# A change to a kernel

A Trainium2 kernel in raw Bass. Each change is traced through the code before it is run; then its result is given, and at the end why.

## The inputs

From the reference program:

~~~python
kernel_name = 'mk_sandwich_d2_jaxref_r4_b7c72c'
~~~

The reference program's inputs, by name, type and shape:

~~~text
L0_attn_x: float32 [8, 512, 512]
L0_ffn_factors: float32 [8, 512, 512]
L0_ffn_bias: float32 [512]
L1_attn_norm_scale: float32 [512]
L1_attn_split_scale: float32 [512]
L1_attn_Wq: float32 [512, 512]
L1_attn_Wk: float32 [128, 512]
L1_attn_Wv: float32 [128, 512]
L1_attn_Wo: float32 [512, 512]
L1_ffn_gate_w: float32 [1408, 512]
L1_ffn_up_w: float32 [1408, 512]
L1_ffn_down_w: float32 [512, 1408]
L1_ffn_gate_s: float32 [1408]
L1_ffn_up_s: float32 [1408]
L1_ffn_down_s: float32 [512]
~~~

## The kernel

This version passes the check below. Parts that the changes do not touch are left out, as marked.

~~~python
from contextlib import ExitStack
import concourse.bass as bass
from concourse import mybir
P = 128
B = 8
N = 512
T = N // P
HEADS = 8
GROUPS = 2
DH = 64
HPG = HEADS // GROUPS
INTER = 1408
# ... lines 13 to 23 left out
def tile_of(t, i):
    if isinstance(i, int):
        return t[:, i, :]
    return t[:, bass.ds(i, 1), :].rearrange("p a n -> p (a n)")
def rows_of(dram, b):
    if isinstance(b, int):
        return dram[b, :, :].rearrange("(t p) n -> p t n", p=P)
    return dram[bass.ds(b, 1), :, :].rearrange("a (t p) n -> p (a t) n", p=P)
def blocks_of(row):
    return row.rearrange("p (t c) -> p t c", t=T)
def products(nc, out, pairs):
    for n, (lhsT, rhs) in enumerate(pairs):
        last = nc.tensor.matmul(out, lhsT, rhs, start=(n == 0), stop=(n == len(pairs) - 1))
    return last
def wait_alone(eng, s, sem, value):
    eng.wait_ge(sem, value)
    if not isinstance(value, int):
# ... lines 41 to 67 left out
class FirstNorm:
    def __init__(self, nc, s, stack, name):
        def sb(what, shape):
            return stack.enter_context(nc.sbuf_tensor(f"{name}_{what}", shape, F32, side="right"))
        def sem(what):
            return s.stack.enter_context(nc.semaphore(f"{name}_{what}"))
# ... lines 74 to 89 left out
def attention_and_map(nc, s, resident, x_in, xt_in, factors, bias, x_out, attention_buffers, following):
    if True:
        def sb(name, shape, dt=F32):
            return resident.enter_context(nc.sbuf_tensor(name, shape, dt))
        def sem(name):
            return s.stack.enter_context(nc.semaphore("a0_" + name))
# ... lines 96 to 98 left out
        prob = sb("prob", [P, T, N])
# ... lines 100 to 128 left out
        ptl = [sb(f"ptl{p}", [P, T, N], F32R) for p in range(2)]
# ... lines 130 to 132 left out
        m_xn = [x_scaled, prob]
        m_xth, m_xtl = [xh[1], xth0], [xl[1], xtl0]
        mixed = xt
        score = [s.banks.enter_context(nc.psum_tensor(f"score{i}", [P, N], F32)) for i in range(2)]
        turned = [s.banks.enter_context(nc.psum_tensor(f"turned{i}", [P, N], F32)) for i in range(2)]
        context = [s.banks.enter_context(nc.psum_tensor(f"context{i}", [P, N], F32)) for i in range(T)]
        s.score, s.turned, s.output, s.side = score, turned, context[:2], context[2:]
# ... lines 140 to 151 left out
        turn_ready, hi_ready, lo_ready = sem("turn_ready"), sem("hi_ready"), sem("lo_ready")
# ... lines 153 to 156 left out
        m_turned, mix = score, [turned[0], turned[1], context[0], context[1]]
        def map_sem(name):
            return s.stack.enter_context(nc.semaphore("f0_" + name))
# ... lines 160 to 162 left out
        m_xn_ready, m_turn_ready, m_hi_ready, m_lo_ready = (
            map_sem("xn_ready"), map_sem("turn_ready"), map_sem("hi_ready"), map_sem("lo_ready"))
        mix_ready, mixed_ready, m_own_obn, m_ostats, m_opool, m_oscales = (
            map_sem("mix_ready"), map_sem("mixed_ready"), map_sem("own_obn"), map_sem("ostats"), map_sem("opool"),
# ... lines 167 to 170 left out
        s.first_map.mix_ready, s.first_map.mixed_ready, s.first_map.lo_ready = mix_ready, mixed_ready, m_lo_ready
        s.first_map.turn_ready, s.first_map.weights = m_turn_ready, weights
        s.first_map.ctx_normed, s.first_map.added = ctx_normed, m_added
        g, rest = s.g, s.first_map
# ... lines 175 to 178 left out
        def _(sp):
# ... lines 180 to 217 left out
            rest.store_last = store_last
        @block.gpsimd
        def _(pool):
# ... lines 221 to 231 left out
            def scaled_x(b, tiles):
                if b == 0:
                    pool.wait_ge(*((first_scaled, 1) if tiles[0] == 0 else (scales, 1)))
                elif tiles[0] == 0:
# ... lines 236 to 241 left out
            def probabilities(b, p, t):
                pool.wait_ge(inv_ready, b * T + t + 1)
                nc.gpsimd.tensor_scalar(prob[:, t, :], prob[:, t, :], inv_sum[:, p * T + t:p * T + t + 1],
# ... lines 245 to 282 left out
            def body(b, p, first, last):
# ... lines 284 to 297 left out
                elif not first:
# ... lines 299 to 304 left out
                elif not last:
# ... lines 306 to 309 left out
                elif not last:
# ... lines 311 to 342 left out
            rest.pool_body, rest.pool_end, rest.add = map_body, map_end, map_add
        @block.scalar
        def _(act):
# ... lines 346 to 354 left out
            def copy_upper(b, t):
                act.wait_ge(scored, b * T + t + 1)
                nc.scalar.copy(upper[t][:, :], score[t % 2][:, (t + 1) * P:]).then_inc(copied, 1)
            def exp(b, p, t):
# ... lines 359 to 361 left out
                nc.scalar.activation(prob[:, t, :], score[t % 2][:, :], ACT.Exp,
# ... lines 363 to 370 left out
            def hi_of_prob(b, p, g):
                act.wait_ge(turn_ready, b * T + g + 1)
                nc.scalar.copy(pth[p][:, :, block_at(g)], blocks_of(turned[g % 2][:, :])).then_inc(hi_ready, 1)
            def norm(b, t):
# ... lines 375 to 377 left out
                elif b * T + t >= 4:
# ... lines 379 to 391 left out
            def map_hi(b, p, t):
# ... lines 393 to 397 left out
                nc.scalar.copy(m_xth[p][:, :, block_at(t)], blocks_of(m_turned[t % 2][:, :])).then_inc(m_hi_ready, 1)
# ... lines 399 to 409 left out
            def body(b, p, first, last):
# ... lines 411 to 431 left out
                elif first:
# ... lines 433 to 438 left out
                elif first:
# ... lines 440 to 445 left out
                elif first:
# ... lines 447 to 453 left out
                elif not first:
# ... lines 455 to 475 left out
            def query_weights_hi(k):
# ... lines 477 to 479 left out
                nc.scalar.activation(g.wqh[:, k, :], s.prob[:, k, :], ACT.Identity,
# ... lines 481 to 500 left out
            rest.norm = map_norm
        @block.vector
        def _(dve):
            def tile_stats(b, t):
                if b == 0:
                    dve.wait_ge(first_x_loaded[t], 16)
                elif t == 0:
# ... lines 508 to 533 left out
            def maximum(b, p, t):
# ... lines 535 to 537 left out
                nc.vector.reduce_max(neg_max[:, p * T + t:p * T + t + 1], score[t % 2][:, :], AX,
# ... lines 539 to 543 left out
            def lo_of_prob(b, p, g):
                dve.wait_ge(hi_ready, b * T + g + 1)
                nc.vector.tensor_tensor(ptl[p][:, :, block_at(g)], blocks_of(turned[g % 2][:, :]),
                                        pth[p][:, :, block_at(g)].bitcast(F32), ALU.subtract).then_inc(lo_ready, 1)
# ... lines 548 to 576 left out
            def map_lo(b, p, t):
                dve.wait_ge(m_hi_ready, b * T + t + 1)
                nc.vector.tensor_tensor(m_xtl[p][:, :, block_at(t)], blocks_of(m_turned[t % 2][:, :]),
                                        m_xth[p][:, :, block_at(t)].bitcast(F32), ALU.subtract).then_inc(m_lo_ready, 1)
            def mixed_of(b, t):
# ... lines 582 to 586 left out
                nc.vector.scalar_tensor_tensor(out=mixed[:, t, :], in0=mix[t][:, :], scalar=RANK ** -0.5,
                                               in1=bias_rows[:, :], op0=ALU.mult, op1=ALU.add).then_inc(mixed_ready, 1)
            def map_tile_output_stats(b, t):
                dve.wait_ge(mixed_ready, b * T + t + 1)
# ... lines 591 to 606 left out
            def body(b, p, first, last):
# ... lines 608 to 627 left out
                elif not first:
# ... lines 629 to 658 left out
                elif first:
# ... lines 660 to 697 left out
            def query_weights_lo(k):
# ... lines 699 to 701 left out
                nc.vector.scalar_tensor_tensor(out=g.wql[:, k, :], in0=s.prob[:, k, :], scalar=s.feature[:, 3, k:k + 1],
# ... lines 703 to 749 left out
            rest.mixed_of, rest.tile_output_stats, rest.output_stats = mixed_of, map_tile_output_stats, map_output_stats
        @block.tensor
        def _(pe):
            def scores(b, p, t, first):
# ... lines 754 to 760 left out
                for r in range(t):
                    nc.tensor.transpose(score[t % 2][:, block_at(r)], upper[r][:, block_at(t - r - 1)],
                                        s.identity[:, :])
                for k in range(T):
                    if first and t == 0:
                        pe.wait_ge(xl_ready, k + 1)
                    for l, r in ((xh, xh), (xl, xh), (xh, xl)):
                        own = nc.tensor.matmul(score[t % 2][:, t * P:], l[p][:, k, block_at(t)], r[p][:, k, t * P:],
# ... lines 769 to 771 left out
            def turn(b, p, g, first):
                pe.wait_ge(prob_ready, b * T + g + 1)
                if not (first and g < 2):
                    pe.wait_ge(lo_ready, b * T + g - 1)
                for k in range(T):
                    last = nc.tensor.transpose(turned[g % 2][:, block_at(k)], prob[:, g, block_at(k)], s.identity[:, :])
                last.then_inc(turn_ready, 1)
            def contexts(b, p, t):
                if t == 0:
                    pe.wait_ge(xtl_ready, (b + 1) * T)
                    pe.wait_ge(lo_ready, (b + 1) * T)
                if b > 0:
                    pe.wait_ge(ctx_normed, (b - 1) * T + t + 1)
                products(nc, context[t][:, :],
                         [(l[p][:, k, block_at(t)], r[p][:, k, :])
                          for k in range(T) for l, r in ((xth, pth), (xtl, pth), (xth, ptl))]).then_inc(ctx_ready, 1)
# ... lines 788 to 808 left out
            def map_turn(b, p, t):
# ... lines 810 to 814 left out
                for k in range(T):
                    last = nc.tensor.transpose(m_turned[t % 2][:, block_at(k)], m_xn[p][:, t, block_at(k)],
                                               s.identity[:, :])
                last.then_inc(m_turn_ready, 1)
            def mixes(b, p, t):
# ... lines 820 to 825 left out
                if b > 0:
                    pe.wait_ge(mixed_ready, (b - 1) * T + t + 1)
# ... lines 828 to 843 left out
            rest.mixes = mixes
def prepare(nc, s):
    s.identity = s.stack.enter_context(nc.sbuf_tensor("identity", [P, P], F32))
# ... lines 847 to 851 left out
    with nc.Block() as block:
        @block.gpsimd
        def _(pool):
# ... lines 855 to 857 left out
            nc.gpsimd.memset(s.identity[:, :], 0.0).then_inc(zeroed, 1)
            pool.wait_ge(zeroed, 1)
            nc.gpsimd.affine_select(out=s.identity[:, :], in_=s.identity[:, :], compare_op=ALU.not_equal,
                                    fill=1.0, base=0, pattern=[[-1, P]], channel_multiplier=1)
HALF = (slice(0, DH), slice(DH, P))
UNITS = HEADS * T
# ... lines 864 to 883 stand in the diff
LOW_WEIGHTS = (14, 16, 18, 20, 22, 24)
INNER_FROM = 26
TILES_AHEAD = 2
assert max(LOW_WEIGHTS) < INNER_FROM
OUTPUT_WEIGHTS = (14, 16, 18, 20)
def side_schedule():
    shares, end = [], {}
    waiting = [(name, 1 if name[0] == "h" or name == "v" else 3 * T) for name in NAMES]
    at = room = 0
    for u in range(UNITS):
        shares.append([])
        room = min(room, 0) + (SHARE_BESIDE_OUT if (u - OUT_LAG) % T < 2 else SHARE if u < 6 * T else SHARE_AT_END)
        while waiting and room >= 0.5:
# ... lines 897 to 903 stand in the diff
                break
            step = min(count - at, max(1, int(room / cost + 0.5)))
            shares[u].append((name, at, at + step, at + step == count))
            room -= step * cost
            at += step
            if at == count:
                end[name] = u
                waiting.pop(0)
                at = 0
# ... lines 913 to 919 stand in the diff
ADD = [at + 1 for at in NORM]
# ... lines 921 to 937 stand in the diff
    return [name for name in NAMES if END[name] + min(lag, LAG.get(name, lag)) == u
            and side_runs(name, first, last, drain)]
def side_runs(name, first, last, drain):
    if name[0] == "w":
        return not first
    return not drain and (not last or name in IN_LAST)
BY_MAP = sum(MAP_PIECES)
def first_piece(b):
    return BY_MAP + sum(len(steps) for steps in STEP_PIECES[:b])
# ... lines 947 to 960 left out
def attention_fetch(nc, s, stack, norm_scale, split_scale, wq_t, wk_t, wv_t, wo_t, x_in):
    def sb(name, shape):
        return stack.enter_context(nc.sbuf_tensor("g_" + name, shape, F32, side="right"))
    s.prob = sb("prob", [P, T, N])
# ... lines 965 to 967 left out
    s.raw_k, s.raw_v = blocks_of(s.out_sum[:, 0, :]), blocks_of(s.out_sum[:, 1, :])
    s.piece_loaded = [s.stack.enter_context(nc.semaphore(f"f1_piece_loaded{i}")) for i in range(T + 2)]
    s.piece_read, s.lo_step, s.lo_turned = [
        s.stack.enter_context(nc.semaphore("f1_" + name)) for name in ("piece_read", "lo_step", "lo_turned")]
    s.w_loaded = s.stack.enter_context(nc.semaphore("a1_w_loaded"))
    s.x_first_loaded = s.stack.enter_context(nc.semaphore("a1_x_first_loaded"))
    def fetch(sp, when):
        if when == "start":
            for dst, src in ((s.prob[:, :, :], wq_t), (s.total[:, :, :], wo_t),
                             (blocks_of(s.out_sum[:, 0, :]), wk_t), (blocks_of(s.out_sum[:, 1, :]), wv_t)):
# ... lines 978 to 983 left out
def attention_tensors(nc, s, stack):
    def sb(name, shape, dt=F32):
        return stack.enter_context(nc.sbuf_tensor("g_" + name, shape, dt))
# ... lines 987 to 997 left out
    g.q = sb("q", [P, HEADS, N], F32R)
    g.pth, g.ptl = sb("pth", [P, 2, T, N], F32R), sb("ptl", [P, 2, T, N], F32R)
    g.woh, g.wol = sb("woh", [P, T, N], F32R), sb("wol", [P, T, N], F32R)
    g.v_lo_part = sb("v_lo_part", [DH, 2, N])
    g.v_turned = sb("v_turned", [P, N])
# ... lines 1003 to 1011 left out
    def sem(name):
        return s.stack.enter_context(nc.semaphore("a1_" + name))
# ... lines 1014 to 1017 left out
def grouped_attention(nc, s, x_in, x_out, gated, norm_in):
    if True:
        def sem(name):
            return s.stack.enter_context(nc.semaphore("a1_" + name))
        own, rest = s.g, s.first_map
        wqh, wql, wkh, wkl, wvh, wvl = own.wqh, own.wql, own.wkh, own.wkl, own.wvh, own.wvl
        woh, wol, hth, htl, res, h, q = own.woh, own.wol, own.hth, own.htl, own.res, own.h, own.q
        kh, kl, v, pth, ptl, oh, ol = own.kh, own.kl, own.v, own.pth, own.ptl, own.oh, own.ol
        v_lo_part, xn, v_turned = own.v_lo_part, own.xn, own.v_turned
        x, prob, total, out_sum, feature = s.x_pair, s.prob, s.total, s.out_sum, s.feature
        bn, mv = norm_in.bn, norm_in.mv
        lo_row = h[0:1, 0, 0:P]
        var, power, exponents = own.var, own.power, own.exponents
# ... lines 1031 to 1038 stand in the diff
        own_bn, stats, pool_step, scales = norm_in.own_bn, norm_in.stats, sem("pool_step"), sem("scales")
        h_ready, kept_ready, exponents_set = sem("h_ready"), sem("kept_ready"), sem("exponents_set")
        side_ready, side_hi, side_free = sem("side_ready"), sem("side_hi"), sem("side_free")
        scored, max_ready, exp_ready = sem("scored"), sem("max_ready"), sem("exp_ready")
        inv_ready, prob_ready = sem("inv_ready"), sem("prob_ready")
        turn_ready, hi_ready, lo_ready = sem("turn_ready"), sem("hi_ready"), sem("lo_ready")
        out_ready, part_ready, sum_ready = sem("out_ready"), sem("part_ready"), sem("sum_ready")
        oh_ready, ol_ready, k_repeated = sem("oh_ready"), sem("ol_ready"), sem("k_repeated")
        xn_ready, total_ready = sem("xn_ready"), sem("total_ready")
        ostats, opool, oscales = sem("ostats"), sem("opool"), sem("oscales")
        normed_ready, added = sem("normed_ready"), sem("added")
        last_added = sem("last_added")
        block = s.block
# ... lines 1052 to 1058 stand in the diff
                if isinstance(b, int) and b == B - 1:
                    sp.wait_ge(last_added, T)
                else:
                    sp.wait_ge(added, (b + 2) * T)
                sp.dma_start(rows_of(x_out, b), res[:, :, :]).then_inc(stored, 16)
            def body(b, p, first, last):
                def load_x(b, p):
# ... lines 1066 to 1078 left out
                if first:
                    repeat_k(-1, 1)
                    rest.store_last()
# ... lines 1082 to 1086 left out
                if last:
                    sp.wait_ge(s.lo_step, 1)
                    sp.dma_start(lo_row, s.lo_column).then_inc(s.lo_turned, 16)
                    sp.wait_ge(side_ready, side_use(b, "q3") + 1)
# ... lines 1091 to 1093 left out
                else:
                    n, end = first_piece(b), first_piece(b + 1)
                    sp.wait_ge(side_ready, side_use(b, "h3") + 1)
# ... lines 1097 to 1099 left out
                    for at in range(n + 2, end):
# ... lines 1101 to 1104 left out
            def repeat_k(b, p):
                sp.wait_ge(side_free, side_use(b, "k") + 1)
# ... lines 1107 to 1114 left out
            sp.wait_ge(scored, B * UNITS)
            gated.load_weights(sp, 2)
            sp.wait_ge(out_ready, B * HEADS - 1)
            gated.load_weights(sp, 3)
            sp.wait_ge(out_ready, B * HEADS)
            gated.load_weights(sp, 4)
            gated.load_weights(sp, 5)
            sp.wait_ge(side_ready, side_use(B, "wo3") + 1)
# ... lines 1123 to 1132 left out
        def _(pool):
# ... lines 1134 to 1136 left out
            def scales_of(b, p, part):
                at = b * 6
                if part == 0:
                    if not is_first(b):
                        pool.wait_ge(h_ready, b * T)
                        pool.wait_ge(kept_ready, b)
                        if not isinstance(b, int):
# ... lines 1144 to 1155 left out
                elif part == 1:
# ... lines 1157 to 1172 left out
            def normalise(g, u):
                wait_alone(pool, s, inv_ready, g + 1)
                at = u % 4
                nc.gpsimd.tensor_scalar(prob[:, at, :], prob[:, at, :], inv_sum[:, at:at + 1],
# ... lines 1177 to 1201 left out
            rest.pool_body(B - 2)
# ... lines 1203 to 1206 left out
            rest.pool_body(B - 1)
            rest.pool_end()
# ... lines 1209 to 1212 left out
            def step(b, p, u, first, last, drain):
                if u > 0 or not first:
                    if not drain or u == 0:
                        normalise(b * UNITS + u - 1, u + 3)
                if first and u - 1 in LAST_MAP:
                    rest.add(B - 1, LAST_MAP.index(u - 1))
                if first and u - 1 in OUTPUT_WEIGHTS:
                    output_weights_lo(OUTPUT_WEIGHTS.index(u - 1))
                for m, at in enumerate(CONVERT):
                    if at + 1 == u and not drain:
                        lo_of_output(b, m)
                    if at + 1 - UNITS == u and not first:
                        lo_of_output(b - 1, m)
                if u in RESIDUAL and not first:
                    residual(b - 1, 1 - p, RESIDUAL.index(u))
# ... lines 1228 to 1230 left out
                if u in ADD and not first and not drain:
                    add(b - 1, ADD.index(u))
                if not last and not drain:
                    if first and u in FIRST_SCALES:
                        scales_of(1, 1, FIRST_SCALES.index(u))
# ... lines 1236 to 1241 left out
            def body(b, p, first, last):
                for u in range(UNITS):
# ... lines 1244 to 1250 left out
            pool.wait_ge(out_ready, B * HEADS)
# ... lines 1252 to 1259 left out
        def _(act):
# ... lines 1261 to 1270 left out
            def hi_of(b, p, name):
                act.wait_ge(side_ready, side_use(b, name) + 1)
                src = side[side_at(b, name)]
                if name[0] == "h":
                    t = int(name[1])
                    last = nc.scalar.copy(hth[:, :, t * P:(t + 1) * P], blocks_of(src[:, :]))
                elif name[0] == "q":
# ... lines 1278 to 1280 left out
                elif name == "k":
                    for g in range(GROUPS):
                        last = nc.scalar.copy(kh[HALF[g], 1 - p, g, :], src[HALF[g], :])
                elif name == "vt":
                    last = nc.scalar.copy(v_turned[:, :], src[:, :])
# ... lines 1286 to 1289 left out
            def exp(g, u, first):
# ... lines 1291 to 1294 left out
                nc.scalar.activation(prob[:, at, :], score[u % 2][:, :], ACT.Exp, bias=neg_max[:, at:at + 1],
                                     scale=1.0, accum_out=row_sum[:, at:at + 1]).then_inc(exp_ready, 1)
            def v_lo_of(head, hd):
                act.wait_ge(out_ready, head + 1)
                nc.scalar.copy(v_lo_part[:, hd % 2, :], output[HALF[1], :]).then_inc(part_ready, 1)
            def output_weights_hi(k):
                if k == 0:
                    act.wait_ge(rest.mix_ready, B * T)
# ... lines 1303 to 1310 left out
            act.wait_ge(rest.weights, 2)
# ... lines 1312 to 1317 left out
            rest.norm(B - 2, 0)
            hi_of(-1, 1, "h2")
            rest.norm(B - 2, 1)
            hi_of(-1, 1, "h3")
            rest.norm(B - 2, 2)
            rest.norm(B - 2, 3)
            act.wait_ge(rest.turn_ready, B * T)
            hi_of(-1, 1, "k")
            act.wait_ge(rest.mix_ready, (B - 1) * T)
            hi_of(-1, 1, "q0")
            hi_of(-1, 1, "vt")
            def step(b, p, u, first, last, drain):
                g = b * UNITS + u
                turn_u = u - TURN_LAG
                if not (first and turn_u < 0) and not (drain and turn_u >= 0):
                    if turn_u % T == 0 and not (first and turn_u < 2 * T):
                        act.wait_ge(out_ready, b * HEADS + turn_u // T - 1)
# ... lines 1335 to 1341 stand in the diff
                if not drain:
                    exp(g, u, first)
                if first and u in LAST_MAP:
                    rest.norm(B - 1, LAST_MAP.index(u))
                if first and u in OUTPUT_WEIGHTS:
                    output_weights_hi(OUTPUT_WEIGHTS.index(u))
                done = u - OUT_LAG - 1
                if done % T == 0 and not (first and done < 0) and not (drain and done >= 0):
                    v_lo_of(b * HEADS + done // T, done // T)
                if u in NORM and not first:
                    norm(b - 1, NORM.index(u))
                if u in H and not drain:
                    h_of(b + 1, 1 - p, H.index(u))
                if last and not drain and u in HIGH_WEIGHTS:
                    gated.high_part(act, HIGH_WEIGHTS.index(u) // 3, HIGH_WEIGHTS.index(u) % 3)
            def body(b, p, first, last):
                for u in range(UNITS):
# ... lines 1359 to 1381 left out
        def _(dve):
# ... lines 1383 to 1399 left out
            def lo_of(b, p, name, part=None):
                dve.wait_ge(side_hi, side_split(b, name))
                if name == "vt":
                    dve.wait_ge(side_free, side_use(b, name))
                    dve.sem_inc(side_free, 1)
                    return
                src = side[side_at(b, name)]
                if name[0] == "h":
                    cols = slice(int(name[1]) * P, (int(name[1]) + 1) * P)
                    last = nc.vector.tensor_tensor(htl[:, :, cols], blocks_of(src[:, :]),
                                                   hth[:, :, cols].bitcast(F32), ALU.subtract)
                elif name[0] == "q":
                    m = int(name[1])
                    for e, half in (enumerate(HALF) if part is None else [(part, HALF[part])]):
                        last = nc.vector.tensor_tensor(q[HALF[1 - e], 2 * m + e, :], src[half, :],
                                                       q[half, 2 * m + e, :].bitcast(F32), ALU.subtract)
                elif name == "k":
                    for g in range(GROUPS):
                        last = nc.vector.tensor_tensor(kl[HALF[g], 1 - p, g, :], src[HALF[g], :],
                                                       kh[HALF[g], 1 - p, g, :].bitcast(F32), ALU.subtract)
                else:
                    last = nc.vector.tensor_tensor(v[:, p, :, :, DH:],
                                                   src[:, :].rearrange("p (t g d) -> p t g d", t=T, g=GROUPS),
                                                   v[:, p, :, :, 0:DH].bitcast(F32), ALU.subtract)
                if part != 0:
                    last.then_inc(side_free, 1)
            def total_of(b, use, t):
                dve.wait_ge(side_ready, use + 1)
                dve.wait_ge(xn_ready, b * T + t + 1)
                dve.wait_ge(added, b * T + t + 1)
                nc.vector.scalar_tensor_tensor(out=total[:, t, :], in0=mixed_bank(b, use)[:, :],
                                               scalar=kept[:, b % 2, 1, t:t + 1], in1=xn[:, t % 2, :],
                                               op0=ALU.add, op1=ALU.add).then_inc(side_free, 1)
                dve.wait_ge(side_free, use + 1)
# ... lines 1434 to 1439 left out
            def sum_of(b, hd):
                dve.wait_ge(part_ready, b * HEADS + hd + 1)
# ... lines 1442 to 1444 left out
                nc.vector.tensor_tensor(out_sum[HALF[hd % 2], m % T, :], output[HALF[0], :],
                                        v_lo_part[:, hd % 2, :], ALU.add).then_inc(sum_ready, 1)
            def hi_of_output(b, m):
                dve.wait_ge(sum_ready, b * HEADS + 2 * m + 2)
# ... lines 1449 to 1451 left out
            def mixed_of(t):
                rest.mixed_of(B - 1, t)
                rest.tile_output_stats(B - 1, t)
# ... lines 1455 to 1465 left out
            lo_of(-1, 1, "h0")
            lo_of(-1, 1, "h1")
            mixed_of(0)
            lo_of(-1, 1, "h2")
            lo_of(-1, 1, "h3")
            mixed_of(1)
            mixed_of(2)
            lo_of(-1, 1, "k")
            lo_of(-1, 1, "q0")
            lo_of(-1, 1, "vt")
            mixed_of(3)
            rest.output_stats(B - 1)
            def step(b, p, u, first, last, drain):
                g = b * UNITS + u
                if not drain:
                    dve.wait_ge(scored, g + 1)
                    at = u % 4
                    nc.vector.reduce_max(neg_max[:, at:at + 1], score[u % 2][:, :], AX,
                                         negate=True).then_inc(max_ready, 1)
                if (u > 0 or not first) and (not drain or u == 0):
                    at = (u - 1) % 4
                    dve.wait_ge(exp_ready, g)
                    nc.vector.reciprocal(inv_sum[:, at:at + 1], row_sum[:, at:at + 1]).then_inc(inv_ready, 1)
                for name in side_done(u, first, last, drain, 2):
                    if name in SPLIT:
                        lo_of(b, p, name, 0 if name == "q0" else None)
                if u == END["q0"] + 3 and side_runs("q0", first, last, drain):
                    lo_of(b, p, "q0", 1)
                turn_u = u - TURN_LAG
                if not (first and turn_u < 0) and not (drain and turn_u >= 0):
# ... lines 1496 to 1502 stand in the diff
                        total_of(b - 1, side_use(b, name), int(name[2]))
                done = u - SUM_LAG
                if done % T == 0 and not (first and done < 0) and not (drain and done >= 0):
                    hd = done // T
                    sum_of(b, hd)
                for m, at in enumerate(CONVERT):
                    if at == u and not drain:
                        hi_of_output(b, m)
                    if at - UNITS == u and not first:
                        hi_of_output(b - 1, m)
                if not last and not drain and u in STEP_PIECES[b]:
                    read_piece(nc, s, dve, first_piece(b) + STEP_PIECES[b].index(u))
                if last and not drain and u == LOW_COLUMN:
                    low_column()
                if last and not drain and u == LOW_COUNT:
                    low_count()
                if last and not drain and u in LOW_WEIGHTS:
                    gated.low_part(dve, LOW_WEIGHTS.index(u) // 3, LOW_WEIGHTS.index(u) % 3)
                for t in range(T):
                    if first and u == FIRST_STATS[t]:
                        stats_of(1, 1, t)
                    if u == STATS[t] and b < B - 1:
                        stats_of(b + 2, p, t)
            def body(b, p, first, last):
                for u in range(UNITS):
# ... lines 1528 to 1532 left out
            def last_total(t):
                total_of(B - 1, side_use(B, f"wo{t}"), t)
# ... lines 1535 to 1550 left out
            add_last(1)
            gated.hidden_of(dve, 0, 0, 2, True)
            add_last(2)
            add_last(3)
            gated.hi_of_hidden(dve, 0, 0, 2, True)
            gated.hidden_of(dve, 0, 0, 3, True)
            gated.hi_of_hidden(dve, 0, 0, 3, True)
# ... lines 1558 to 1591 stand in the diff
                    pe.wait_ge(ol_ready, (b + 1) * T)
                    if b == 1:
                        pe.wait_ge(own.wo_lo, T)
                for m in range(start, end):
                    k, n = m // 3, m % 3
                    if name in ("k", "vt"):
                        wh, wl = (wkh, wkl) if name == "k" else (wvh, wvl)
                        pairs = split(wh[:, k, :], wl[:, k, :], hth[:, k, :], htl[:, k, :])
                    else:
                        cols = slice(int(name[-1]) * P, (int(name[-1]) + 1) * P)
                        pairs = (split(wqh[:, k, cols], wql[:, k, cols], hth[:, k, :], htl[:, k, :])
                                 if name[0] == "q" else
                                 split(oh[:, k, cols], ol[:, k, cols], woh[:, k, :], wol[:, k, :]))
# ... lines 1605 to 1608 left out
            def last_mix(t):
                rest.mixes(B - 1, (B - 1) % 2, t)
            gated.pe_counts(pe)
            pe.wait_ge(rest.ctx_normed, B * T)
# ... lines 1613 to 1621 left out
            pe.wait_ge(own.wq_lo, T)
            side_share(-1, "q0", 0, 3 * T, True)
            side_share(-1, "vt", 0, 3 * T, True)
            last_mix(3)
            pe.wait_ge(rest.lo_ready, B * T)
            def step(b, p, u, first, last, drain):
                g = b * UNITS + u
# ... lines 1629 to 1641 stand in the diff
                    hd, row = u // T, u % T
                    if u == 0:
                        pe.wait_ge(side_free, side_use(b - 1, "q0") + 1)
                        pe.wait_ge(k_repeated, (b + 1) * 64)
                    elif u % (2 * T) == 0:
                        pe.wait_ge(side_free, side_use(b, f"q{u // (2 * T)}") + 1)
                    if not (first and u < 2):
                        pe.wait_ge(exp_ready, g - 1)
                    lhsT = q[:, hd, row * P:(row + 1) * P]
                    products(nc, score[u % 2][:, :], [(lhsT, kh[:, p, hd // HPG, :]), (lhsT, kl[:, p, hd // HPG, :])]
                             ).then_inc(scored, 1)
                out_u = u - OUT_LAG
                if out_u % T < 2 and not (first and out_u < 0) and not (drain and out_u >= 0):
                    hd = out_u // T
                    if out_u % T == 0:
                        pe.wait_ge(lo_ready, (b * HEADS + hd + 1) * T)
                        if not (first and hd == 0):
                            pe.wait_ge(sum_ready, b * HEADS + hd)
                    for t in (out_u % T * 2, out_u % T * 2 + 1):
                        lhsT = v[:, p if out_u >= 0 else 1 - p, t, hd % HEADS // HPG, :]
                        nc.tensor.matmul(output[:, :], lhsT, pth[:, hd % 2, t, :],
                                         start=(t == 0), stop=False)
                        mm = nc.tensor.matmul(output[:, :], lhsT, ptl[:, hd % 2, t, :], start=False,
                                              stop=(t == T - 1))
                    if t == T - 1:
                        mm.then_inc(out_ready, 1)
                if not drain:
                    for name, start, end, done in side_works(u, first, last, drain):
                        side_share(b, name, start, end, done)
            def body(b, p, first, last):
                for u in range(UNITS):
                    step(b, p, u, first, last, False)
            def last_steps(with_lo):
                halves = (range(0, 2), range(2, 4))
                for u in range(INNER_FROM, UNITS):
                    step(B - 1, (B - 1) % 2, u, False, True, False)
                    if u == INNER_FROM:
                        pe.wait_ge(side_free, side_use(B, "wo0") - 1)
                        gated.weights_of(pe, 0, with_lo)
                    if u == INNER_FROM + 2:
                        pe.wait_ge(side_free, side_use(B, "wo0"))
                    if u < INNER_FROM + 4:
                        gated.inner_part(pe, 0, 0, (u - INNER_FROM) // 2, halves[(u - INNER_FROM) % 2], with_lo)
                step(B, 0, 0, False, True, True)
                step(B, 0, 1, False, True, True)
                gated.weights_of(pe, 1, with_lo)
                pe.wait_ge(exp_ready, B * UNITS - 1)
                gated.inner_part(pe, 0, 1, 0, range(T), with_lo)
                step(B, 0, 2, False, True, True)
                pe.wait_ge(exp_ready, B * UNITS)
                gated.inner_part(pe, 0, 1, 1, halves[0], with_lo)
                step(B, 0, 3, False, True, True)
                gated.inner_part(pe, 0, 1, 1, halves[1], with_lo)
                step(B, 0, 5, False, True, True)
                step(B, 0, 6, False, True, True)
                gated.weights_of(pe, 2, with_lo)
                gated.inner_of(pe, 0, 0, 2, with_lo)
                for t in range(T):
                    side_share(B, f"wo{t}", 0, 3 * T, True)
# ... lines 1701 to 1707 stand in the diff
            for b in range(B - 1):
                body(b, b % 2, b == 0, False)
            for u in range(INNER_FROM):
                step(B - 1, (B - 1) % 2, u, False, True, False)
# ... lines 1712 to 1720 stand in the diff
def pair_at(p, i):
    return (p * INNER_PAIRS + T // 2 + i) % 2 * 2
def parts_done(i):
    return 3 * (i + 1) if i < TILES_AHEAD else 3 * TILES_AHEAD + i - TILES_AHEAD + 1
class Gated:
    def __init__(self, nc, s, stack, weights, gate_s, up_s, down_s, x_in, out, norm_in):
        self.nc, self.s, self.x_in, self.out, self.weights = nc, s, x_in, out, weights
        self.scale_in = (gate_s, up_s, down_s)
        g = s.g
        def sem(name):
            return s.stack.enter_context(nc.semaphore("f1_" + name))
        with ExitStack() as places:
            self.raw = self.tensors(nc, places, "raw_", F32).w
        own = self.tensors(nc, stack, "f_", F32R)
        w, xn_first, xn_second = own.w, own.xn_first, own.xn_second
        self.hidden, self.hh, self.hl, self.silu, self.y = own.hidden, own.hh, own.hl, own.silu, own.y
        self.obn, self.omv, self.ove, self.ors, self.oshift = own.obn, own.omv, own.ove, own.ors, own.oshift
        self.down_scale = own.down_scale
# ... lines 1739 to 1747 stand in the diff
        self.raw_loaded = [sem(f"raw_loaded{i}") for i in range(4)]
        self.x_loaded = [sem(f"x_loaded{p}") for p in range(2)]
        self.scale_loaded, self.wh_ready, self.wl_ready, self.stored = (
            sem("scale_loaded"), sem("wh_ready"), sem("wl_ready"), sem("stored"))
        self.xn_ready, self.turn_ready, self.th_ready, self.tl_ready = (
            sem("xn_ready"), sem("turn_ready"), sem("th_ready"), sem("tl_ready"))
# ... lines 1754 to 1759 left out
    def tensors(self, nc, stack, prefix, kind):
        def sb(name, shape, dt=F32):
            return stack.enter_context(nc.sbuf_tensor(prefix + name, shape, dt))
# ... lines 1763 to 1817 left out
        at = (i + p) % 2
# ... lines 1819 to 1860 left out
    def silu_of(self, act, b, p, i, first):
# ... lines 1862 to 1864 left out
        self.nc.scalar.activation(self.silu[:, (i + p) % 2, :], self.inner[pair_at(p, i)][:, :], ACT.Silu,
# ... lines 1866 to 1872 left out
    def hi_of_xt(self, act, b, p, t):
# ... lines 1874 to 1876 left out
        self.nc.scalar.copy(self.xth[:, :, t * P:(t + 1) * P],
                            blocks_of(self.inner[turn_bank(p, t)][:, :])).then_inc(self.th_ready, 1)
# ... lines 1879 to 1915 left out
    def hidden_of(self, dve, b, p, i, first):
# ... lines 1917 to 1920 left out
        at = (i + p) % 2
        self.nc.vector.scalar_tensor_tensor(out=self.hidden[:, at, :], in0=self.inner[pair_at(p, i) + 1][:, :],
# ... lines 1923 to 1925 left out
        at = (i + p) % 2
# ... lines 1927 to 1941 left out
    def lo_of_xt(self, dve, b, p, t):
        dve.wait_ge(self.th_ready, b * T + t + 1)
        cols = slice(t * P, (t + 1) * P)
        self.nc.vector.tensor_tensor(self.xtl[:, :, cols], blocks_of(self.inner[turn_bank(p, t)][:, :]),
                                     self.xth[:, :, cols].bitcast(F32), ALU.subtract).then_inc(self.tl_ready, 1)
    def y_of(self, dve, b, t):
        dve.wait_ge(self.down_used, (b + 1) * IT)
        dve.wait_ge(self.added, b * T + t + 1)
        self.nc.vector.tensor_tensor(self.y[:, t, :], self.down[t][:, :], self.down_scale[:, :],
# ... lines 1951 to 1993 left out
    def turn(self, pe, b, p, t):
        pe.wait_ge(self.xn_ready, b * T + t + 1)
        pe.wait_ge(self.hidden_ready, b * IT - 1 + t // 2)
        for k in range(T):
            cols = slice(k * P, (k + 1) * P)
            last = self.nc.tensor.transpose(self.inner[turn_bank(p, t)][:, cols], self.xn[t][:, cols],
                                            self.s.identity[:, :])
        last.then_inc(self.turn_ready, 1)
    def inner_part(self, pe, p, i, j, blocks, with_lo):
        w = self.w[i]
        for k in blocks:
            cols = slice(k * P, (k + 1) * P)
            pairs = [(w[:, 0, j, cols], self.xth[:, k, :]), (w[:, 0, j, cols], self.xtl[:, k, :])]
            if with_lo:
                pairs.append((w[:, 1, j, cols], self.xth[:, k, :]))
            for n, (lhsT, rhs) in enumerate(pairs):
                last = self.nc.tensor.matmul(self.inner[pair_at(p, i) + j][:, :], lhsT, rhs,
# ... lines 2011 to 2022 left out
    def down_of(self, pe, b, p, i, with_lo, bank_free=None):
# ... lines 2024 to 2026 left out
        at = (i + p) % 2
        for t in range(T):
            if bank_free is not None:
                pe.wait_ge(*bank_free[t])
            cols = slice(t * P, (t + 1) * P)
            hh, hl, wh, wl = self.hh[:, at, cols], self.hl[:, at, cols], self.w[i][:, 0, 2, :], self.w[i][:, 1, 2, :]
            halves = ((hh, wh), (hl, wh), (hh, wl)) if with_lo else ((hh, wh), (hl, wh))
            for n, (l, r) in enumerate(halves):
                last = self.nc.tensor.matmul(self.down[t][:, :], l, r, start=(i == 0 and n == 0),
# ... lines 2036 to 2056 left out
def four_blocks(nc, x_in, xt_in, factors, bias, norm_scale, split_scale, wq_t, wk_t, wv_t, wo_t,
# ... lines 2058 to 2060 left out
    with ExitStack() as stack:
# ... lines 2062 to 2066 left out
        with ExitStack() as tensors, ExitStack() as started, ExitStack() as banks, nc.Block() as s.block:
            s.banks = banks
            def attention_buffers():
# ... lines 2070 to 2073 left out
                s.x_pair = stack.enter_context(nc.sbuf_tensor("x_pair", [P, 2, T, N], F32, side="right"))
# ... lines 2075 to 2108 left out
~~~

## The check

Each version is built for the chip and then run in the instruction-level simulator with its race detector on. The run must end, and the outputs must be finite and agree with the reference within bounds. A version can fail by a data race, a semaphore race, a deadlock, NaN or inf, wrong values, a read of memory that it has not written, or a refusal by the build. The simulator fills memory that was never written with NaN and refuses most reads of bytes that still belong to an earlier tile. The race detector takes semaphore waits and drains, with what follows from them, as order. Queue order serves between TensorE's matmuls and transposes, except in the row-tile case below; on another engine it does not order a compute instruction's write after an earlier compute instruction's read, whatever the distance. It also counts as data races, when nothing orders them, two engines on one PSUM bank and 32-partition quadrant, reads included; two matmuls from different row tiles of one tiling mode into one bank and quadrant; and two Pool instructions in which different Q7 cores both read or both write the same 16 partitions, the cores being counted from each operand's start partition. A wait on an engine's compute instruction covers its earlier compute instructions. Most reads of SBUF or PSUM bytes last written under another tensor's name are refused, padding included.

## Change 1, to the kernel above

~~~diff
--- before.py
+++ after.py
@@ -864,20 +864,20 @@
 TURN_LAG = 4
 OUT_LAG = 9
 SUM_LAG = OUT_LAG + 2
-NAMES = ["v", "q1", "q2", "q3", "h0", "h1", "wo0", "wo1", "h2", "h3", "wo2", "k", "wo3", "q0", "vt"]
+NAMES = ["q1", "v", "q2", "q3", "h0", "wo0", "h1", "wo1", "h2", "wo2", "h3", "wo3", "k", "q0", "vt"]
 SPLIT = [name for name in NAMES if name[0] != "w"]
-OWN = ("v", "q1", "q2", "q3")
+OWN = ("q1", "v", "q2", "q3")
 IN_LAST = OWN + ("h0", "h1", "h2", "h3")
 FIRST_STATS, FIRST_SCALES = (0, 1, 2, 2), (3, 4)
-STATS = (16, 18, 21, 22)
+STATS = (18, 19, 22, 24)
 SCALES = (31, 0)
-H = (5, 6, 8, 11)
+H = (5, 6, 9, 13)
 CONVERT = (25, 26, 32, 39)
-SHARE, SHARE_AT_END, SHARE_BESIDE_OUT = 8, 7, 3
+SHARE, SHARE_AT_END, SHARE_BESIDE_OUT = 6, 5, 3
 LAST_MAP = (0, 1, 2, 3)
 PIECES = 3 * IT
 MAP_PIECES = (0, 0, 2, 2, 0, 0, 2, 2)
-STEP_PIECES = [(20, 26, 28, 30)] * 4 + [(20, 28, 30)] * 3
+STEP_PIECES = [(21, 23, 27, 29)] * 4 + [(21, 27, 29)] * 3
 assert sum(MAP_PIECES) + sum(len(steps) for steps in STEP_PIECES) == PIECES
 LOW_COLUMN, LOW_COUNT = 1, 4
 HIGH_WEIGHTS = (12, 13, 15, 17, 21, 24)
@@ -897,7 +897,7 @@
             name, count = waiting[0]
             cost = 2 if name[0] == "h" or name == "v" else 1
             i = NAMES.index(name)
-            earliest = [end[n] + (2 if n[0] == "w" else 3) for n in NAMES[max(i - 2, 0):max(i - 1, 0)] if n in end]
+            earliest = [end[n] + 3 for n in NAMES[max(i - 3, 0):max(i - 2, 0)] if n in end]
             earliest += {"wo0": [CONVERT[-1] - UNITS + 2], "k": [end.get("h3", 0) + 3],
                          "h0": [H[0] + 2], "h1": [H[1] + 2], "h2": [H[2] + 2], "h3": [H[3] + 2]}.get(name, [])
             if at == 0 and earliest and max(earliest) > u:
@@ -913,7 +913,8 @@
     assert not waiting
     return shares, end
 SHARES, END = side_schedule()
-AHEAD = len(SPLIT) - len(OWN)
+PROLOGUE = [name for name in SPLIT if name not in OWN]
+AHEAD = len(PROLOGUE)
 WO = [END[f"wo{t}"] for t in range(T)]
 RESIDUAL = [at - 1 for at in WO]
 NORM = [WO[1] + 4, WO[1] + 5, WO[3] + 4, WO[3] + 5]
@@ -921,17 +922,19 @@
 LAG = {"vt": 1}
 assert max(END[name] + LAG.get(name, 2) for name in SPLIT) < UNITS
 def side_at(b, name):
-    return side_use(b, name) % 2
+    return side_bank(side_use(b, name))
+def side_bank(use):
+    return use % 2 if use < AHEAD else 2 - (use - AHEAD) % 3
 def side_use(b, name):
     if isinstance(b, int) and b <= 0:
-        return AHEAD + b * len(SPLIT) + SPLIT.index(name)
+        return AHEAD + SPLIT.index(name) if b == 0 else PROLOGUE.index(name)
     j = NAMES.index(name)
     if isinstance(b, int) and b >= B - 1 and name[0] == "w":
         missing = [n for n in NAMES[:j] if n in SPLIT and (b == B or n not in IN_LAST)]
         j -= len(missing) + (len(SPLIT) - len(IN_LAST) if b == B else 0)
     return b * len(NAMES) + (AHEAD - T + j)
 def side_split(b, name):
-    return b * len(SPLIT) + (AHEAD + SPLIT.index(name) + 1)
+    return b * len(SPLIT) + (AHEAD + SPLIT.index(name) + 1) if b >= 0 else PROLOGUE.index(name) + 1
 def side_works(u, first, last, drain):
     return [w for w in SHARES[u] if side_runs(w[0], first, last, drain)]
 def side_done(u, first, last, drain, lag):
@@ -1031,8 +1034,8 @@
         shift, kept, rms, inv_rms, hs, hshift = own.shift, own.kept, own.rms, own.inv_rms, own.hs, own.hshift
         obn, omv, ove, ors, oshift = own.obn, own.omv, own.ove, own.ors, own.oshift
         neg_max, row_sum, inv_sum = own.neg_max, own.row_sum, own.inv_sum
-        score, side, output = s.score, s.side, s.output[0]
-        turned = [s.turned[0], s.turned[1], s.output[1]]
+        score, side, output = s.score, [s.side[0], s.side[1], s.output[1]], s.output[0]
+        turned = s.turned
         x_loaded = [s.x_first_loaded, sem("x_loaded1")]
         res_loaded, stored = sem("res_loaded"), sem("stored")
         s.attended_stored = stored
@@ -1052,7 +1055,7 @@
         def is_first(b):
             return isinstance(b, int) and b == 0
         def mixed_bank(b, use):
-            return (turned if b == B - 1 else side)[use % 2]
+            return turned[use % 2] if b == B - 1 else side[side_bank(use)]
         @block.sync
         def _(sp):
             def store(b):
@@ -1335,7 +1338,7 @@
                     act.wait_ge(turn_ready, g - TURN_LAG + 1)
                     at = turn_u % T
                     nc.scalar.copy(pth[:, (turn_u // T) % 2, :, at * P:(at + 1) * P],
-                                   blocks_of(turned[(g - TURN_LAG) % 3][:, :])).then_inc(hi_ready, 1)
+                                   blocks_of(turned[g % 2][:, :])).then_inc(hi_ready, 1)
                 for name in side_done(u, first, last, drain, 1):
                     if name in SPLIT:
                         hi_of(b, p, name)
@@ -1496,7 +1499,7 @@
                     dve.wait_ge(hi_ready, g - TURN_LAG + 1)
                     cols = slice(turn_u % T * P, (turn_u % T + 1) * P)
                     at = (turn_u // T) % 2
-                    nc.vector.tensor_tensor(ptl[:, at, :, cols], blocks_of(turned[(g - TURN_LAG) % 3][:, :]),
+                    nc.vector.tensor_tensor(ptl[:, at, :, cols], blocks_of(turned[g % 2][:, :]),
                                             pth[:, at, :, cols].bitcast(F32), ALU.subtract).then_inc(lo_ready, 1)
                 for name in side_done(u, first, last, drain, 1):
                     if name not in SPLIT:
@@ -1558,34 +1561,38 @@
             gated.dve_rest(dve)
         @block.tensor
         def _(pe):
-            def side_bank(use):
-                if not (isinstance(use, int) and use < 2):
+            def side_bank_free(b, use):
+                if use == AHEAD:
+                    pe.wait_ge(rest.mixed_ready, B * T)
+                elif use > AHEAD and b < B:
+                    pe.wait_ge(side_free, use - 2)
+                elif use >= 2:
                     pe.wait_ge(side_free, use - 1)
             def turn_h(b, use, t):
-                side_bank(use)
+                side_bank_free(b - 1, use)
                 pe.wait_ge(h_ready, b * T + t + 1)
                 for k in range(T):
                     cols = slice(k * P, (k + 1) * P)
-                    last = nc.tensor.transpose(side[use % 2][:, cols], h[:, t % 2, cols], s.identity[:, :])
+                    last = nc.tensor.transpose(side[side_bank(use)][:, cols], h[:, t % 2, cols], s.identity[:, :])
                 last.then_inc(side_ready, 1)
             def turn_v(b, use):
-                side_bank(use)
+                side_bank_free(b, use)
                 pe.wait_ge(side_hi, side_split(b - 1, "vt"))
                 for t in range(T):
                     cols = slice(t * P, (t + 1) * P)
-                    last = nc.tensor.transpose(side[use % 2][:, cols], v_turned[:, cols], s.identity[:, :])
+                    last = nc.tensor.transpose(side[side_bank(use)][:, cols], v_turned[:, cols], s.identity[:, :])
                 last.then_inc(side_ready, 1)
             def split(lh, ll, rh, rl):
                 return ((lh, rh), (ll, rh), (lh, rl))
             def side_share(b, name, start, end, done):
                 use = side_use(b, name)
-                out = mixed_bank(b - 1, use) if name[0] == "w" else side[use % 2]
+                out = mixed_bank(b - 1, use) if name[0] == "w" else side[side_bank(use)]
                 if name[0] == "h":
                     return turn_h(b + 1, use, int(name[1]))
                 if name == "v":
                     return turn_v(b, use)
                 if start == 0:
-                    side_bank(use)
+                    side_bank_free(b, use)
                 if name == "k" and start == 0:
                     pe.wait_ge(side_free, side_use(b, "h3") + 1)
                 if name == "wo0" and start == 0:
@@ -1629,13 +1636,13 @@
                 turn_u = u - TURN_LAG
                 if not (first and turn_u < 0) and not (drain and turn_u >= 0):
                     pe.wait_ge(prob_ready, g - TURN_LAG + 1)
-                    if first and turn_u < 3:
-                        pe.wait_ge(rest.mixed_ready, (B - 1) * T + (1, 2, 4)[turn_u])
+                    if first and turn_u < 2:
+                        pe.wait_ge(rest.mixed_ready, (B - 1) * T + turn_u + 1)
                     else:
-                        pe.wait_ge(lo_ready, g - TURN_LAG - 2)
+                        pe.wait_ge(lo_ready, g - TURN_LAG - 1)
                     for k in range(T):
                         cols = slice(k * P, (k + 1) * P)
-                        mm = nc.tensor.transpose(turned[(g - TURN_LAG) % 3][:, cols], prob[:, turn_u % 4, cols],
+                        mm = nc.tensor.transpose(turned[g % 2][:, cols], prob[:, turn_u % 4, cols],
                                                  s.identity[:, :])
                     mm.then_inc(turn_ready, 1)
                 if not drain:
@@ -1701,7 +1708,7 @@
                 gated.weights_of(pe, 3, with_lo)
                 gated.inner_of(pe, 0, 0, 3, with_lo)
                 gated.down_of(pe, 0, 0, 0, with_lo, (
-                    (sum_ready, B * HEADS), (lo_ready, B * UNITS),
+                    (sum_ready, B * HEADS), (side_free, side_use(B - 1, "wo2")),
                     (side_free, side_use(B, "wo2") + 1), (side_free, side_use(B, "wo3") + 1)))
                 gated.down_of(pe, 0, 0, 1, with_lo)
                 gated.pe_rest(pe, with_lo)
@@ -1712,9 +1719,9 @@
             pe.wait_ge(s.lo_step, 3)
             lo_count = pe.value_load(s.lo_counts, min_val=0, max_val=1)
             with pe.If(lo_count > 0):
+                last_steps(True)
+            with pe.Else():
                 last_steps(False)
-            with pe.Else():
-                last_steps(True)
 INNER_PAIRS = IT + T // 2
 def turn_bank(p, t):
     return (p * INNER_PAIRS + t // 2) % 2 * 2 + t % 2
@@ -1739,9 +1746,10 @@
         self.w, self.xn = w, [xn_first[:, 0, :], xn_first[:, 1, :], xn_second[:, 0, :], xn_second[:, 1, :]]
         self.inner_scale = g.bits[:, 0:2 * IT].rearrange("p (a i) -> p a i", a=2)
         self.x, self.xth, self.xtl = s.x_pair, g.hth, g.htl
-        first = side_use(B - 1, "wo2") % 2
-        self.inner = [s.side[first], s.side[1 - first], s.score[0], s.score[1]]
-        self.down = [s.output[0], s.output[1], s.turned[0], s.turned[1]]
+        side = [s.side[0], s.side[1], s.output[1]]
+        last = side_use(B - 1, "wo3")
+        self.inner = [side[side_bank(last - 1)], side[side_bank(last)], s.score[0], s.score[1]]
+        self.down = [s.output[0], side[side_bank(last - 2)], s.turned[0], s.turned[1]]
         self.bn, self.mv, self.ve, self.rs, self.shift = norm_in.bn, norm_in.mv, norm_in.ve, norm_in.rs, norm_in.shift
         self.own_bn, self.stats, self.pool_step, self.scales = (
             norm_in.own_bn, norm_in.stats, norm_in.pool_step, norm_in.scales)
~~~

### Trace

**Step 1. Hunks in order.**
- Constants: `NAMES` is reordered (q1 before v, the wo pieces interleaved with the h pieces). `STATS`, `H`, `SHARE` (8 to 6), `SHARE_AT_END` (7 to 5) and `STEP_PIECES` move.
- `side_schedule`: the start bound becomes `end[n] + 3` for the name three places back instead of two.
- `PROLOGUE`, `AHEAD`: names that run before block 0.
- `side_bank(use)`, `side_use`, `side_split`: three side banks after the prologue, two before.
- Bank lists: `s.output[1]` (context[1]) moves from `turned` to `side`; `turned` has two banks.
- `mixed_bank`: follows `side_bank`.
- ACT and DVE turn readers: `turned[g % 2]`.
- PE: `side_bank_free`, with waits on `mixed_ready` or `side_free`.
- PE turn: `lo_ready` bound is `g - TURN_LAG - 1`.
- `down_of` bank waits, `self.inner`, `self.down`: new banks.
- `last_steps(True)` and `last_steps(False)` change branches.

**Step 2. Use numbers.** SPLIT has 11 names: q1 v q2 q3 h0 h1 h2 h3 k q0 vt. PROLOGUE is h0 h1 h2 h3 k q0 vt, so AHEAD = 7 and block -1 has uses 0 to 6. Block 0 (no wo) has q1 = 7, v = 8, ..., k = 15, q0 = 16, vt = 17. Block 1 is 15 + 3 + j: q1 = 18, vt = 32. Block 7 ends at wo3 = 108 + 11 = 119. For b = 8, wo0 has j = 5 - 5 - 3 = -3, giving 120, and wo3 gives 123. The sequence has no gaps.

**Step 3. Are the three side banks freed before reuse?** `side_bank` gives 7→2, 8→1, 9→0, 10→2. Use 7 goes to context[1], which is `mix[3]`; `pe.wait_ge(rest.mixed_ready, B * T)` covers its last read. Use 8 follows use 5 on bank 1: the wait is `side_free >= 6`, which is uses 0 to 5. Use 9 follows use 6: wait 7. Use 10 follows use 7: wait 8. In general the predecessor is use-3 and count use-2 is right, provided `side_free` rises in use order. Step 6 tests that proviso.

**Step 4. The turn banks.** Turn n = g-4 goes to bank n % 2. Its predecessor n-2 must be split, which is `lo_ready >= n - 1 = g - 5`, as written. For n = 0 and 1 in block 0, `mixed_ready` 29 and 30 release mix[0] and mix[1], the same two banks. ACT and DVE index `g % 2`, which equals (g-4) % 2. These lines agree.

**Step 5. The schedule by hand.** The share for u % 4 = 0, 1, 2, 3 is 6, 3, 3, 6 below u = 24 and 5, 3, 3, 5 from there on. The h pieces and v cost 2 with count 1; the rest count 12.
- q1: 6+3+3, END 2. u3: v (END 3), then q2 4; u4: 6; u5: 2, END 5, and q3 1.
- q3: 1, 4, 10, and 2 more at u8, END 8; h0 also at u8. wo0 cannot start before 39-32+2 = 9: 3, 3, 6, END 11.
- u12: h1 (END 12), wo1 4; then 7, 10, END 15. u15 also takes h2 and 2 of wo2; u16: 8; u17: 11; u18: END 18, h3 at 18.
- wo3: u19 6, u20 6, END 20. k: bound wo2+3 = 21 and h3+3 = 21, so 3, 3, 6, END 23.
- q0: u24 5, u25 8, u26 11, u27 1 more, END 27 with room 4.
- vt: its bound is wo3 + 3 = 23, so it starts at u27 with 4; u28 9; u29 12. END 29.

The build's assertion holds: q0 gives 27 + 2 = 29, vt gives 29 + 1 = 30, both below 32. `assert not waiting` holds too.

**Step 6. Does DVE release uses in order at the end of block 0?** A split name runs in DVE at END + `min(2, LAG.get(name, 2))`. With `LAG = {"vt": 1}`, vt runs at u = 30. q0 runs part 0 at u = 29, where `if part != 0: last.then_inc(side_free, 1)` gives no increment. Part 1, which does increment, is under `if u == END["q0"] + 3`, which is u = 30.

Within one DVE step the loop `for name in side_done(u, first, last, drain, 2)` comes first, and the q0 part 1 test stands after it. So at u = 30 the DVE stream holds `lo_of(b, p, "vt", None)` and then `lo_of(b, p, "q0", 1)`.

The vt branch is `dve.wait_ge(side_free, side_use(b, name))` and then `dve.sem_inc(side_free, 1)`. For b = 0 the wait is for 17. Uses 0 to 15 have given 16 by then (k releases at u = 25). The seventeenth is q0's, use 16, whose increment sits behind this wait on the same engine. The Trainium skill's page on the PSUM buffer states that the VectorE queue is strict FIFO, so nothing after the wait passes it.

**Step 7. Could some other increment supply the seventeenth?** The printed increments of `side_free` are `lo_of`, the vt `sem_inc` and `total_of`. `total_of` serves only wo names, and `side_runs` returns `not first` for these, so none exists in block 0. `total_of` itself waits for `use + 1` after its own increment, so the counter is one per use with no spare. `side_runs("vt", True, False, False)` is true, so the wait is reached. The stop is certain.

**Step 8. Was the old schedule different here?** With the old shares q0 ends at 27 and vt at 30, so vt ran at u = 31, one step after q0's part 1 at 30. The smaller shares and the new order brought vt one step earlier; the counter use is unchanged.

**Step 9. Anything before u = 30 in block 0?** q1 is freed at u = 4 and needed by scores at u = 8; q2 at 7 for 16; q3 at 10 for 24. The lo part of v is written at DVE step 5, ahead of the turn split at u = 7 whose `lo_ready` the first out step waits for at u = 9. No earlier race shows.

**Step 10. The swapped branches.** `low_count` is left out, so the sense of `lo_count` is not visible; this comes after the stop anyway. The new `down` waits also lie in the tail.

**Step 11. Forecast.** The wait order of vt before q0 part 1 at u = 30 of block 0 should hold DVE for ever; PE, ACT and Pool then starve on `max_ready`, `inv_ready` and `side_free`. It is met before any tail concern and on every schedule. A deadlock is expected.

Verdict before the run: it deadlocks (chance of passing: 4 in 100).

### Result

The version deadlocked.

~~~text
DeadlockException: Deadlock detected!
simulate(): machine quiescent with 14 timeline(s) still parked — deadlock:
  Core 0: DVE waits for an instruction of its own.
  The program has branches, so an instruction said to be still to come may never run.
  Core 0: DVE is stuck at I-8026 (EventSemaphore, just before kernel.py:1417): a1_side_free (Sem230) is 16 and must be >= 17. DVE I-8026 (EventSemaphore, just before kernel.py:1417) would add 1, but DVE is stuck at it; 107 more instructions would add to it.
  Core 0: ACT is stuck at I-5840 (EventSemaphore, just before kernel.py:1298): a1_max_ready (Sem232) is 31 and must be >= 32. DVE I-8032 (TensorReduce, kernel.py:1486) would add 1, but comes 3 instructions after I-8026, where DVE is stuck; 224 more instructions would add to it.
  Core 0: PL is stuck at I-4385 (TensorScalarPtr, kernel.py:1179): a1_inv_ready (Sem234) is 30 and must be >= 31. DVE I-8034 (Reciprocal, kernel.py:1491) would add 1, but comes 4 instructions after I-8026, where DVE is stuck; 225 more instru
~~~

## Trying a fix

Step 6 found it: a1_side_free is 16, and vt's wait for 17 at DVE I-8026 stands before q0's part 1 release at u = 30. ACT (31 of 32) and Pool (30 of 31, line cut) starve behind it. Part 1 must precede the loop.

~~~diff
--- before.py
+++ after.py
@@ -1490,9 +1490,9 @@
                     dve.wait_ge(exp_ready, g)
                     nc.vector.reciprocal(inv_sum[:, at:at + 1], row_sum[:, at:at + 1]).then_inc(inv_ready, 1)
+                if u == END["q0"] + 3 and side_runs("q0", first, last, drain):
+                    lo_of(b, p, "q0", 1)
                 for name in side_done(u, first, last, drain, 2):
                     if name in SPLIT:
                         lo_of(b, p, name, 0 if name == "q0" else None)
-                if u == END["q0"] + 3 and side_runs("q0", first, last, drain):
-                    lo_of(b, p, "q0", 1)
                 turn_u = u - TURN_LAG
                 if not (first and turn_u < 0) and not (drain and turn_u >= 0):
~~~

At u = 30 q0 now gives its increment (in block 0 the seventeenth) before vt waits for it, in every block where both run; no count or bank changes. The other releases, wo pieces included, fall in use order. The tail's down[1] wait of 117 is one low, but PE has already waited for 119. The swapped lo_count branches and left-out waits, never reached before, remain the risk; a pass is more likely than not. Chance of passing: 72 in 100.

The patched version passed the check.

The run confirms the reordering, and the forecast of a pass held; the patched version was not run on a chip. It cures the fault: q0's release now comes before vt's wait, and no part of the change is given up. "Part 1 must precede the loop" is too strong: it need only precede vt's wait. The printed `LAG` entry is another place to mend: a lag of 2 for vt would put its wait at u = 31, one step after q0's part 1 (not run). The low `down[1]` wait and the swapped branches were not tested alone.

## Why change 1 failed

The rule: an instruction behind an unmet wait on the same engine does not run, so a wait must not stand before the engine's own increment that it counts. The message shows it, and the Trainium skill's PSUM page calls the VectorE queue strict FIFO. Before the change only the schedule protected these lines, by keeping vt's step after that of q0's second half. A chip would hang too (not run).

The trace in hindsight. The forecast was right, and step 6 decided it. Recounting gives the same ends in steps 5 and 8: q0 27 and vt 29 new, 27 and 30 old.

Step 11 is false in one detail, "PE, ACT and Pool then starve on `max_ready`, `inv_ready` and `side_free`". PE's first unmet wait by the printed code is `lo_ready`: at u = 0 of block 1 the turn needs 32 - 4 - 1 = 27, and DVE stopped after 26. The `side_free` wait comes later in that step.

Step 8 is wrong to credit the smaller shares with the earlier vt. With the old shares, the new order and start bound would end q0 at 24 and vt at 27, three steps apart as before; the smaller shares narrowed that gap to two.

Step 10 left the swapped branches open; the patched version leaves them alone and passes.

To carry over. When a change to a schedule moves work between steps, recompute the order in which each engine issues the items, within a step and across steps, and check that any increment of the same engine that a wait needs is issued before that wait.
